# Feed-forward layer with routed low-rank update and threshold-selected column mask

A Trainium2 kernel in raw Bass, and a series of changes to it. Each change is traced through the code, then its result is given.

The kernel splits the float32 operands of its large products into a float32r `_hi` part and a `_lo` remainder, and the tensor engine forms each of these products from three matmuls of those parts. The first four blocks take `wq` and `vt1` in the six slices of `STEPS`: the sync engine loads them, the scalar engine copies the `_hi` parts, the vector engine subtracts to make the `_lo` parts, and the tensor engine accumulates in PSUM banks 4 to 7. Later blocks alternate between the two banks of `BANK_G` and two weight buffers, after which token pairs pass through the router, the softmax selection and the products that make the output. Order between engines comes only from counting semaphores such as `wq_hi_done`, `wq_split`, `g_ready` and `g_evicted`.

## The inputs

The reference program's inputs, by name, type and shape:

~~~text
x: float32 [8, 256, 1024]
itok_B_0_7: int32 [8]
L0_cond_W: float32 [1024, 1024]
L0_cond_Wr: float32 [8, 1024]
L0_cond_A: float32 [8, 16, 1024]
L0_cond_B: float32 [8, 1024, 16]
L0_ffn_weight: float32 [1024, 1024]
L0_ffn_bias: float32 [1024]
L0_ffn_centroids: float32 [64, 1024]
L0_ffn_assignments: int32 [1024]
~~~

## The kernel

This version passes the check below. Parts that the changes do not touch are left out, as marked.

~~~python
from contextlib import ExitStack
import concourse.bass as bass
from concourse import mybir
ALU = mybir.AluOpType
ACT = mybir.ActivationFunctionType
AX_X = mybir.AxisListType.X
F32 = mybir.dt.float32
F32R = mybir.dt.float32r
BF16 = mybir.dt.bfloat16
I32 = mybir.dt.int32
U32 = mybir.dt.uint32
P = 128
HALF = 512
LANG_BIAS = 5.0
SCALING = 2.0
THRESHOLD = 0.01
TEMPERATURE = 0.1
NB, S, D, O, FO = 8, 256, 1024, 1024, 1024
E, R, C = 8, 16, 64
ER = E * R
NT = NB * S // P
NPAIR = NT // 2
KD = D // P
KO = O // P
KG = KD + 1
KH = KD // 2
AW = ER + E
AWG = AW + C
A1 = (HALF - C) // 2
A2 = (HALF - A1) // 2
PIECES = 4
JP = KO // PIECES
NQ = 4
STEPS = [(0, 1), (1, 2), (2, 3), (3, 4), (4, 6), (6, 8)]
R11, R21, R22, T1, T2, T3, T4 = range(7)
S1, S2, S3, S4 = range(4)
ROUTER_STEPS = 11
SOFT_STEPS = 7
WARM_UP = 19
BANK_G = [3, 2]
BANK_AW = [0, 4]
BANK_HGT = 6
BANK_X, BANK_Y, BANK_V, BANK_W = range(4)
def adaln_ffn_kernel(nc, x, xt, ids, w9, wq, awt, v1, v2, bias, assign, out):
    x_t = x.rearrange("b s d -> (b s) d")
    out_t = out.rearrange("b s d -> (b s) d")
    with ExitStack() as ctx:
        def sb(name, shape, dt, stack=ctx):
            return stack.enter_context(nc.sbuf_tensor(name, shape, dt))
        def sb_split(name, shape, stack=ctx):
            with nc.sbuf_tensor(name + "_raw", shape, F32) as raw:
                pass
            return raw, sb(name + "_lo", shape, F32R, stack)
        def sem(name):
            return ctx.enter_context(nc.semaphore(name))
        ident = sb("ident", [P, P], F32)
        gb_hi = sb("gb_hi", [P, C], F32R)
        gb_lo = sb("gb_lo", [P, C], F32R)
        onehot_a = sb("onehot_a", [C, FO], BF16)
        iota8 = sb("iota8", [P, E], F32)
        pidx = sb("pidx", [P, 1], F32)
        lang_bias = sb("lang_bias", [P, NB, E], F32)
        ones_b = sb("ones_b", [P, P], BF16)
        hit_sum = sb("hit_sum", [P, 2, C], F32)
        hit_b = sb("hit_b", [P, 2, C], BF16)
# ... lines 66 to 89 left out
        hgt_all = sb("hgt_all", [P, NT * P], F32)
        gop_raw, gop_lo = sb_split("gop", [P, 7, KH, HALF])
        gop_hi_r = sb("gop_hi_r", [P, 3, KH, HALF], F32R)
        with ExitStack() as first_sweep:
            vt1_raw, vt1_lo = sb_split("vt1", [P, KO, HALF], first_sweep)
            vt1_hi = sb("vt1_hi", [P, KO, HALF], F32R, first_sweep)
        gop_hi_t = sb("gop_hi_t", [P, 4, KH, HALF], F32R)
        gb3_raw, gb3_lo = sb_split("gb3", [P, 3, HALF])
        with ExitStack() as early:
            awt_raw = sb("awt_raw", [P, KD, AW], F32, early)
        gb3_hi = sb("gb3_hi", [P, 3, HALF], F32R)
        with ExitStack() as first_blocks:
            wq_raw, wq_lo = sb_split("wq", [P, KO, NQ * P], first_blocks)
            pad0 = sb("pad0", [P, KO * (4 * A2 - NQ * P)], F32, first_blocks)
            wq_hi = sb("wq_hi", [P, KO, NQ * P], F32R, first_blocks)
        with ExitStack() as sweeps:
            vt2_raw, vt2_lo = sb_split("vt2", [P, KO, 4 * A2], sweeps)
# ... lines 107 to 120 left out
            with ExitStack() as early:
                wraw = [sb(f"wraw{b}", [P, KO, P], F32, early) for b in range(2)]
            xt_hi = [sb(f"xt{b}_hi", [P, KD, P], F32R, sweeps) for b in range(2)]
        sl_s_hi = sb("sl_s_hi", [P, 4, KH, P], F32R)
        sl_s_lo = sb("sl_s_lo", [P, 4, KH, P], F32R)
        u = sb("u", [P, 4, HALF], F32)
        nat = [[sb(f"nat{s}{c}", [P, D], F32) for c in range(2)] if s == 0 else
               [sb(f"nat{s}0", [P, D], F32)] for s in range(2)]
        bias_row = sb("bias_row", [P, FO], F32)
        mask_row = sb("mask_row", [P, FO], BF16)
        hgm_hi = [sb(f"hgm{b}_hi", [P, 2 * P], F32R) for b in range(2)]
        hgm_lo = [sb(f"hgm{b}_lo", [P, 2 * P], F32R) for b in range(2)]
        pad1 = sb("pad1", [P, 2 * KD * AWG - 1024 - 512 - 1024], F32)
        sl_a_hi = sb("sl_a_hi", [P, KD, P], F32R)
        sl_a_lo = sb("sl_a_lo", [P, KD, P], F32R)
        sl_22_hi = sb("sl_22_hi", [P, KH, P], F32R)
        sl_22_lo = sb("sl_22_lo", [P, KH, P], F32R)
        nat[1].append(sb("nat11", [P, D], F32))
        pad2 = sb("pad2", [P, 2, KD, P], F32)
        s_raw = sb("s_raw", [P, 4, KH, P], F32)
        ps = ctx.enter_context(nc.psum_tensor("ps", [P, 8, HALF], F32))
        def ps_aw(n):
            at = BANK_AW[n % 2]
            return ps[:, at:at + 2, :]
        ps_hgt = ps[:, BANK_HGT, 0:2 * P]
        wq_landed = [sem(f"wq_landed{p}") for p in range(len(STEPS))]
        wq_hi_done = sem("wq_hi_done")
        wq_split = sem("wq_split")
        v1_landed = [sem(f"v1_landed{p}") for p in range(len(STEPS))]
        v2_landed = [sem(f"v2_landed{p}") for p in range(PIECES)]
        v1_hi = sem("v1_hi")
        v1_split = sem("v1_split")
        v2_hi = sem("v2_hi")
        v2_split = sem("v2_split")
        awt_landed = sem("awt_landed")
        awt_hi = sem("awt_hi")
        awt_split = sem("awt_split")
        ids_landed = sem("ids_landed")
        assign_landed = sem("assign_landed")
        bias_landed = sem("bias_landed")
        w_landed = [sem(f"w_landed{b}") for b in range(2)]
        w_hi_done = sem("w_hi_done")
        w_split = sem("w_split")
        xt_landed = [sem(f"xt_landed{c}") for c in range(2)]
        xt_hi_done = [sem(f"xt_hi_done{c}") for c in range(2)]
        xt_split = [sem(f"xt_split{c}") for c in range(2)]
        nat_landed = [[sem(f"nat_landed{s}{c}") for c in range(2)] for s in range(2)]
        out_stored = [[sem(f"out_stored{s}{c}") for c in range(2)] for s in range(2)]
        const_ready = sem("const_ready")
        setup_step = sem("setup_step")
        g_ready = sem("g_ready")
        g_evicted = sem("g_evicted")
        cent_split = sem("cent_split")
# ... lines 174 to 228 left out
        def w_count(q):
            return q - NQ + 1
        def bank_of(m):
            return NQ + m if m < NQ else BANK_G[(m + 1) % 2]
        def blocks_before(q):
            return q + 1 if q < KG else KG + 2 * (q - KG) + 2
        def chunk_number(n, c):
            return KG + 2 * n + c + 1
        @block.sync
        def _(sp):
            def flat(tile):
                return tile.rearrange("p k t -> p (k t)")
            def load_w(q):
                b = q % 2
                if q <= KG:
                    if q >= NQ + 2:
                        sp.wait_ge(w_split, w_count(q - 2))
                    sp.dma_start(flat(wraw[b][:]), w9[W9[q]]).then_inc(w_landed[b], 16)
                else:
                    sp.wait_ge(g_ready, blocks_before(q - 2))
                    sp.dma_start(flat(w_in_place[b][:]), w9[W9[q]]).then_inc(w_landed[b], 16)
            def load_xt(c, tile):
                sp.dma_start(flat(xt_raw[c][:]), xt[tile]).then_inc(xt_landed[c], 16)
            def load_first(p):
                j0, j1 = STEPS[p]
                at = slice(j0 * HALF, j1 * HALF)
                sp.dma_start(flat(vt1_raw[:, j0:j1, :]), v1[:, at]).then_inc(v1_landed[p], 16)
                sp.dma_start(flat(wq_raw[:, j0:j1, :]), wq[:, at]).then_inc(wq_landed[p], 16)
            def load_v2(p):
                sp.dma_start(flat(vt2_raw[:, JP * p:JP * p + JP, :]), v2[p]).then_inc(v2_landed[p], 16)
            def load_nat(i, c):
                s = i % 2
                if i >= 2:
                    sp.wait_ge(out_stored[s][c], 16 * (i // 2))
                sp.dma_start(nat[s][c][:], x_t[(2 * i + c) * P:(2 * i + c + 1) * P, :]).then_inc(nat_landed[s][c], 16)
            def store(i, c):
                s = i % 2
                sp.wait_ge(result[c], i + 1)
                sp.dma_start(out_t[(2 * i + c) * P:(2 * i + c + 1) * P, :], nat[s][c][:]).then_inc(out_stored[s][c], 16)
            for p in range(len(STEPS)):
                load_first(p)
            load_w(4)
            load_w(5)
            sp.dma_start(flat(awt_raw[:]), awt).then_inc(awt_landed, 16)
            sp.dma_start(ids_raw[:], ids.partition_broadcast(P)).then_inc(ids_landed, 16)
            sp.dma_start(as_raw[:], assign.partition_broadcast(C)).then_inc(assign_landed, 16)
            load_w(6)
            load_w(7)
            sp.wait_ge(g_ready, NQ)
            for p in range(PIECES):
                load_v2(p)
            load_w(8)
            load_w(9)
            load_xt(0, 0)
# ... lines 283 to 314 left out
            sp.wait_ge(result[0], i + 1)
            at = slice(2 * i * P, (2 * i + 1) * P)
            sp.dma_start(out_t[at, 0:HALF], nat[i % 2][0][:, 0:HALF]).then_inc(out_stored[i % 2][0], 16)
            sp.wait_ge(result[0], i + 2)
            sp.dma_start(out_t[at, HALF:FO], nat[i % 2][0][:, HALF:FO]).then_inc(out_stored[i % 2][0], 16)
            for s in range(2):
                for c in range(2):
                    sp.wait_ge(out_stored[s][c], 16 * (NPAIR // 2 + (s == i % 2 and c == 0)))
        @block.gpsimd
        def _(pool):
            nc.gpsimd.memset(ident[:], 0.0).then_inc(const_ready, 1)
            pool.wait_ge(const_ready, 1)
            nc.gpsimd.affine_select(out=ident[:], in_=ident[:], compare_op=ALU.not_equal, fill=1.0, base=0,
                                    pattern=[[-1, P]], channel_multiplier=1).then_inc(const_ready, 1)
            nc.gpsimd.iota(iota8[:], [[1, E]], base=0, channel_multiplier=0,
                           allow_small_or_imprecise_dtypes=True).then_inc(const_ready, 1)
            nc.gpsimd.iota(pidx[:], [[0, 1]], base=0, channel_multiplier=1,
                           allow_small_or_imprecise_dtypes=True).then_inc(const_ready, 1)
            nc.gpsimd.memset(ones_b[:], 1.0).then_inc(const_ready, 1)
        def raw_of(kb, cols):
            at = slice(R11, T3 + 1, T3) if kb % 2 == 0 else slice(R21, R22 + 1)
            return gop_raw[:, at, kb // 2, cols]
        def chunk_cols(c):
            return slice(A1 + c * A2, A1 + (c + 1) * A2)
        @block.scalar
        def _(act):
            def copy(dst, src):
                return nc.scalar.activation(dst, src, ACT.Copy)
            def split_w(q):
                b = q % 2
                if q >= NQ + 2:
                    act.wait_ge(g_ready, blocks_before(q - 2))
                act.wait_ge(w_landed[b], 16 * ((q - NQ) // 2 + 1))
                copy(w_hi[b][:], (wraw if q <= KG else w_in_place)[b][:]).then_inc(w_hi_done, 1)
            def split_first(p):
                j = slice(*STEPS[p])
                act.wait_ge(v1_landed[p], 16)
                copy(vt1_hi[:, j, :], vt1_raw[:, j, :]).then_inc(v1_hi, 1)
                act.wait_ge(wq_landed[p], 16)
                copy(wq_hi[:, j, :], wq_raw[:, j, :]).then_inc(wq_hi_done, 1)
            def split_v2(p):
                act.wait_ge(v2_landed[p], 16)
                j = slice(JP * p, JP * p + JP)
                copy(vt2_hi[:, j, :], vt2_raw[:, j, :]).then_inc(v2_hi, 1)
            def r_part(jj, cols, number):
                act.wait_ge(g_evicted, number)
                copy(gop_hi_r[:, :, jj, cols], gop_raw[:, 0:3, jj, cols]).then_inc(r_hi, 1)
            def t_part(jj):
                act.wait_ge(t_made, KH + jj + 1)
                copy(gop_hi_t[:, :, jj, :], gop_raw[:, T1:T4 + 1, jj, :]).then_inc(t_hi, 1)
            for p in range(len(STEPS)):
                split_first(p)
            split_w(4)
            split_w(5)
            def split_x(c, n):
                act.wait_ge(xt_landed[c], 16 * (n + 1))
                if n == 0:
                    act.wait_ge(w_split, w_count(KD + c))
                else:
                    act.wait_ge(aw_ready[c], n)
                copy(xt_hi[c][:], xt_raw[c][:]).then_inc(xt_hi_done[c], 1)
            for m in range(KG):
                if m == KD:
                    split_x(0, 0)
                    split_x(1, 0)
                elif m >= NQ:
                    split_w(m + 2)
                act.wait_ge(g_ready, m + 1)
                src = ps[:, bank_of(m), :]
                halves = src[:, 0:2 * A1].rearrange("p (h f) -> p h f", h=2)
                copy(gb3_raw[:, 0:2, 0:A1] if m == 0 else raw_of(m - 1, slice(0, A1)), halves)
                copy(gb_hi[:] if m == 0 else aw_hi[:, m - 1, AW:AWG], src[:, 2 * A1:HALF]).then_inc(g_evicted, 1)
                if NQ <= m < NQ + PIECES:
                    split_v2(m - NQ)
                if m == 3:
                    act.wait_ge(awt_landed, 16)
                    copy(aw_hi[:, :, 0:AW], awt_raw[:]).then_inc(awt_hi, 1)
                if m == KD:
                    split_w(m + 2)
                if m >= 2 and m % 2 == 0:
                    r_part(m // 2 - 1, slice(0, A1), m + 1)
            def evict(n, c):
                act.wait_ge(g_ready, chunk_number(n, c))
                halves = ps[:, BANK_G[c], 0:2 * A2].rearrange("p (h f) -> p h f", h=2)
                copy(raw_of(n, chunk_cols(c)) if n < KD else gb3_raw[:, 0:2, chunk_cols(c)],
                     halves).then_inc(g_evicted, 1)
            def router_exp(n):
                act.wait_ge(router, ROUTER_STEPS * n + 4)
                nc.scalar.activation(e2[:], diff[:], ACT.Exp).then_inc(e2_ready, 1)
            def keep_hgt(n):
                act.wait_ge(hgt_ready, n + 1)
                if n == 0:
                    act.wait_ge(setup_step, 7)
                copy(hgt_all[:, 2 * n * P:(2 * n + 2) * P], ps_hgt).then_inc(hgt_stored, 1)
                if n >= 1:
                    act.wait_ge(logits_ready, n)
                copy(hgt_hi[:], ps_hgt).then_inc(hgt_hi_done, 1)
            def softmax_exp(n):
                act.wait_ge(soft, SOFT_STEPS * n + 2)
                if n >= 1:
                    act.wait_ge(soft, SOFT_STEPS * (n - 1) + 5)
                for c in range(2):
                    nc.scalar.activation(ex[:, c, :], ps_aw(n)[:, c, AW:AWG], ACT.Exp, bias=negb[:, c:c + 1],
                                         scale=1.0 / TEMPERATURE, accum_out=esum[:, c:c + 1]).then_inc(exp_done, 1)
            for n in range(NPAIR):
                if n >= 1:
                    split_x(0, n)
                    if n >= 2 and n % 2 == 0:
                        r_part(n // 2 - 1, slice(A1, HALF), chunk_number(n - 1, 1))
                    elif n >= 2:
                        t_part(n // 2 - 1)
                    router_exp(n - 1)
# ... lines 427 to 434 left out
            def keep(dst, bank, i, free, kept):
                if i >= 1:
                    act.wait_ge(free, i)
                copy(u[:, dst, :], ps[:, 4 * (i % 2) + bank, :]).then_inc(kept, 1)
            def hi_a(i):
                act.wait_ge(xt_landed[0], 16 * (NPAIR + i + 1))
                if i == 0:
                    act.wait_ge(g_ready, blocks_before(2 * KG - 2))
                else:
                    act.wait_ge(l1_used, i)
                copy(sl_a_hi[:], xt_raw[0][:]).then_inc(sa_hi, 1)
            def hi_22(i):
                act.wait_ge(xt_landed[1], 16 * (NPAIR + i + 1))
                if i == 0:
                    act.wait_ge(g_ready, blocks_before(2 * KG - 1))
                else:
                    act.wait_ge(l22_used, i)
                copy(sl_22_hi[:], xt_raw[1][:, 1::2, :]).then_inc(s22_hi, 1)
            def hi_s(i):
                act.wait_ge(s_made, i + 1)
                if i == 0:
                    act.wait_ge(g_ready, blocks_before(2 * KG - 1))
                else:
                    act.wait_ge(w_bank, 2 * i)
                copy(sl_s_hi[:], s_raw[:]).then_inc(ss_hi, 1)
            def hi_hgm(i):
                if i == 0:
                    act.wait_ge(aw_ready[1], NPAIR)
                if i >= 2:
                    act.wait_ge(w_bank, 2 * (i - 1))
                copy(hgm_hi[i % 2][:], hgt_all[:, 2 * i * P:(2 * i + 2) * P]).then_inc(hgm_hi_done, 1)
            hi_a(0)
            r_part(KH - 1, slice(A1, HALF), chunk_number(KD - 1, 1))
            t_part(KH - 1)
            router_exp(NPAIR - 1)
# ... lines 470 to 474 left out
            for i in range(NPAIR):
# ... lines 476 to 478 left out
                if i == 0:
                    act.wait_ge(gbd_made, 1)
                    copy(gb3_hi[:], gb3_raw[:]).then_inc(gb3_hi_done, 1)
                    hi_a(1)
                    softmax_exp(NPAIR - 1)
                elif i + 1 < NPAIR:
                    hi_a(i + 1)
                    hi_22(i + 1)
                    hi_hgm(i + 1)
                act.wait_ge(x_bank, 3 * i + 2)
                keep(1, BANK_X, i, result[0], u2_kept)
                act.wait_ge(w_bank, 2 * i + 1)
                keep(3, BANK_W, i, result[1], p5_kept)
                if i == 0:
                    hi_22(1)
                    hi_hgm(1)
                act.wait_ge(x_bank, 3 * i + 3)
                keep(2, BANK_X, i, result[1], u3_kept)
                if i == 0:
                    act.wait_ge(mask_ready, 1)
                    copy(mask_row[:].rearrange("p (c f) -> p c f", c=2), ps[:, 6:8, :]).then_inc(mask_done, 1)
        @block.vector
        def _(dve):
            def rest(dst, src, hi):
                return nc.vector.tensor_tensor(dst, src, hi.bitcast(F32), ALU.subtract)
            def minus(dst, a, b):
                return nc.vector.tensor_tensor(dst, a, b, ALU.subtract)
            def split_w(q):
                b = q % 2
                dve.wait_ge(w_hi_done, w_count(q))
                rest(w_lo[b][:], (wraw if q <= KG else w_in_place)[b][:], w_hi[b][:]).then_inc(w_split, 1)
            def split_first(p):
                j = slice(*STEPS[p])
                dve.wait_ge(v1_hi, p + 1)
                rest(vt1_lo[:, j, :], vt1_raw[:, j, :], vt1_hi[:, j, :]).then_inc(v1_split, 1)
                dve.wait_ge(wq_hi_done, p + 1)
                rest(wq_lo[:, j, :], wq_raw[:, j, :], wq_hi[:, j, :]).then_inc(wq_split, 1)
            def split_v2(p):
                dve.wait_ge(v2_hi, p + 1)
                j = slice(JP * p, JP * p + JP)
                rest(vt2_lo[:, j, :], vt2_raw[:, j, :], vt2_hi[:, j, :]).then_inc(v2_split, 1)
            def t_sums(k, jj, cols, number):
                g = gop_raw[:, :, jj, cols]
                dve.wait_ge(g_evicted, number)
                minus(g[:, T1, :], g[:, T3, :], g[:, R11, :]).then_inc(t_step, 1)
                dve.wait_ge(t_step, 3 * k + 1)
                minus(g[:, T3, :], g[:, R22, :], g[:, T3, :]).then_inc(t_step, 1)
                minus(g[:, T2, :], g[:, R22, :], g[:, T1, :]).then_inc(t_step, 1)
                dve.wait_ge(t_step, 3 * k + 3)
                minus(g[:, T4, :], g[:, T2, :], g[:, R21, :]).then_inc(t_made, 1)
            def r_rest(k, jj, cols):
                dve.wait_ge(t_made, k + 1)
                dve.wait_ge(r_hi, k + 1)
                rest(gop_lo[:, 0:3, jj, cols], gop_raw[:, 0:3, jj, cols], gop_hi_r[:, :, jj, cols]).then_inc(gop_split, 1)
            def t_rest(jj):
                dve.wait_ge(t_hi, jj + 1)
                rest(gop_lo[:, T1:T4 + 1, jj, :], gop_raw[:, T1:T4 + 1, jj, :], gop_hi_t[:, :, jj, :]).then_inc(gop_split, 1)
            for p in range(len(STEPS)):
                split_first(p)
            split_w(4)
            split_w(5)
            def split_x(c, n):
                dve.wait_ge(xt_hi_done[c], n + 1)
                rest(xt_lo[c][:], xt_raw[c][:], xt_hi[c][:]).then_inc(xt_split[c], 1)
# ... lines 543 to 558 left out
            for m in range(KG):
                if m == KD:
                    split_x(0, 0)
                    split_x(1, 0)
                elif m >= NQ:
                    split_w(m + 2)
                dve.wait_ge(g_evicted, m + 1)
                cent = ps[:, bank_of(m), 2 * A1:HALF]
                if m == 0:
                    rest(gb_lo[:], cent, gb_hi[:]).then_inc(cent_split, 1)
                else:
                    rest(aw_lo[:, m - 1, AW:AWG], cent, aw_hi[:, m - 1, AW:AWG]).then_inc(cent_split, 1)
                if NQ <= m < NQ + PIECES:
                    split_v2(m - NQ)
                if m == 3:
                    dve.wait_ge(awt_hi, 1)
# ... lines 575 to 618 left out
            def split_hgt(n):
                dve.wait_ge(hgt_hi_done, n + 1)
                rest(hgt_lo[:], hgt_all[:, 2 * n * P:(2 * n + 2) * P], hgt_hi[:]).then_inc(hgt_split, 1)
            def softmax_max(n):
                base = SOFT_STEPS * n
                dve.wait_ge(logits_ready, n + 1)
                nc.vector.tensor_reduce(mx[:], ps_aw(n)[:, :, AW:AWG], AX_X, ALU.max).then_inc(soft, 1)
                dve.wait_ge(soft, base + 1)
                nc.vector.tensor_scalar(negb[:], mx[:], -1.0 / TEMPERATURE, None, ALU.mult).then_inc(soft, 1)
            def softmax_hits(n):
                base = SOFT_STEPS * n
                dve.wait_ge(exp_done, 2 * n + 2)
                nc.vector.reciprocal(rsum[:], esum[:]).then_inc(soft, 1)
                dve.wait_ge(soft, base + 3)
                for c in range(2):
                    nc.vector.tensor_scalar(hits[:, c, :], ex[:, c, :], rsum[:, c:c + 1], THRESHOLD,
                                            ALU.mult, ALU.is_gt).then_inc(soft, 1)
                dve.wait_ge(soft, base + 5)
                nc.vector.tensor_reduce(qsel[:, 2 * n:2 * n + 2], hits[:], AX_X, ALU.max).then_inc(soft, 1)
                nc.vector.tensor_tensor(hit_sum[:], hit_sum[:], hits[:], ALU.add).then_inc(soft, 1)
            for n in range(1, NPAIR):
# ... lines 640 to 642 left out
                if n >= 2 and n % 2 == 0:
                    t_sums(KH + jj, jj, slice(A1, HALF), chunk_number(n - 1, 1))
                    r_rest(KH + jj, jj, slice(A1, HALF))
                elif n >= 2:
                    t_rest(jj)
                split_x(1, n)
# ... lines 649 to 652 left out
            def s_sums(i):
                for c in range(2):
                    dve.wait_ge(xt_landed[c], 16 * (NPAIR + i + 1))
                if i >= 1:
                    dve.wait_ge(ss_split, i)
                else:
                    for c in range(2):
                        dve.wait_ge(aw_ready[c], NPAIR)
# ... lines 661 to 668 left out
            def rest_a(i):
                dve.wait_ge(sa_hi, i + 1)
                rest(sl_a_lo[:], xt_raw[0][:], sl_a_hi[:]).then_inc(sa_split, 1)
            def rest_22(i):
                dve.wait_ge(s22_hi, i + 1)
                rest(sl_22_lo[:], xt_raw[1][:, 1::2, :], sl_22_hi[:]).then_inc(s22_split, 1)
            def rest_s(i):
                dve.wait_ge(ss_hi, i + 1)
                rest(sl_s_lo[:], s_raw[:], sl_s_hi[:]).then_inc(ss_split, 1)
            def rest_hgm(i):
                dve.wait_ge(hgm_hi_done, i + 1)
                rest(hgm_lo[i % 2][:], hgt_all[:, 2 * i * P:(2 * i + 2) * P], hgm_hi[i % 2][:]).then_inc(hgm_split, 1)
            t_sums(2 * KH - 1, KH - 1, slice(A1, HALF), chunk_number(KD - 1, 1))
            r_rest(2 * KH - 1, KH - 1, slice(A1, HALF))
            rest_a(0)
            route(NPAIR - 1)
# ... lines 685 to 694 left out
            def bank(i, b):
                return ps[:, 4 * (i % 2) + b, :]
            def add11(i):
                dve.wait_ge(y_bank, i + 1)
                dve.wait_ge(p1_kept, i + 1)
                nc.vector.tensor_tensor(u[:, 0, :], bank(i, BANK_Y), u[:, 0, :], ALU.add).then_inc(sum11, 1)
            def add12(i):
                dve.wait_ge(w_bank, 2 * i + 2)
                dve.wait_ge(u2_kept, i + 1)
                nc.vector.tensor_tensor(u[:, 1, :], bank(i, BANK_W), u[:, 1, :], ALU.add).then_inc(sum12, 1)
            def add22(i):
                dve.wait_ge(p5_kept, i + 1)
                dve.wait_ge(u3_kept, i + 1)
                nc.vector.tensor_tensor(u[:, 3, :], bank(i, BANK_X), u[:, 3, :], ALU.add).then_inc(sum22, 1)
            def add21(i):
                dve.wait_ge(v_bank, i + 1)
                dve.wait_ge(u3_kept, i + 1)
                minus(u[:, 2, :], u[:, 2, :], bank(i, BANK_V)).then_inc(sum21, 1)
            def base(i, c, cols=slice(0, FO)):
                at = nat[i % 2][c][:, cols]
                dve.wait_ge(nat_landed[i % 2][c], 16 * (i // 2 + 1))
                nc.vector.scalar_tensor_tensor(out=at, in0=bias_row[:, cols], scalar=qsel[:, 2 * i + c:2 * i + c + 1],
                                               in1=at, op0=ALU.mult, op1=ALU.add).then_inc(based[c], 1)
            def mask(i, c):
                w = u[:, 2 * c:2 * c + 2, :].rearrange("p h f -> p (h f)")
                first, second = (sum11, sum12) if c == 0 else (sum21, sum22)
                dve.wait_ge(first, i + 1)
                dve.wait_ge(second, i + 1)
                nc.vector.scalar_tensor_tensor(out=w, in0=w, scalar=qsel[:, 2 * i + c:2 * i + c + 1], in1=mask_row[:],
                                               op0=ALU.mult, op1=ALU.mult).then_inc(masked[c], 1)
            def finish(i, c):
                w = u[:, 2 * c:2 * c + 2, :].rearrange("p h f -> p (h f)")
                at = nat[i % 2][c][:]
                dve.wait_ge(masked[c], i + 1)
                dve.wait_ge(based[c], i + 1)
                nc.vector.tensor_tensor(at, w, at, ALU.add).then_inc(result[c], 1)
            softmax_max(NPAIR - 1)
            s_sums(1)
# ... lines 733 to 741 left out
            dve.wait_ge(count_ready, 1)
            nc.vector.tensor_scalar(csel[:], ps[0:C, 7, 0:P], 0.0, None, ALU.is_gt).then_inc(csel_ready, 1)
            add12(0)
            dve.wait_ge(mask_done, 1)
# ... lines 746 to 748 left out
            for i in range(1, NPAIR):
                if i == 1:
# ... lines 751 to 756 left out
                    finish(0, 1)
                else:
                    add22(i - 1)
                    add21(i - 1)
# ... lines 761 to 775 left out
            i = NPAIR - 1
            f1, f2 = slice(0, HALF), slice(HALF, FO)
            at = nat[i % 2][0]
            def mask_last(h, cols, done):
                dve.wait_ge(done, i + 1)
                nc.vector.scalar_tensor_tensor(out=u[:, h, :], in0=u[:, h, :], scalar=qsel[:, 2 * i:2 * i + 1],
                                               in1=mask_row[:, cols], op0=ALU.mult, op1=ALU.mult).then_inc(masked[0], 1)
            def finish_last(h, cols):
                dve.wait_ge(masked[0], i + 1 + h)
                dve.wait_ge(based[0], i + 1)
                nc.vector.tensor_tensor(at[:, cols], u[:, h, :], at[:, cols], ALU.add).then_inc(result[0], 1)
            base(i, 0)
            mask_last(0, f1, sum11)
            base(i, 1)
            finish_last(0, f1)
            add22(i)
            add21(i)
            mask(i, 1)
            finish(i, 1)
            add12(i)
            mask_last(1, f2, sum12)
            finish_last(1, f2)
        @block.tensor
        def _(pe):
            def three(dst, l_hi, l_lo, r_hi, r_lo, start, stop):
                nc.tensor.matmul(dst, l_hi, r_hi, start=start, stop=False, skip_group_check=True)
                nc.tensor.matmul(dst, l_hi, r_lo, start=False, stop=False, skip_group_check=True)
                return nc.tensor.matmul(dst, l_lo, r_hi, start=False, stop=stop, skip_group_check=True)
            pe.wait_ge(const_ready, 2)
            for _ in range(WARM_UP):
                nc.tensor.transpose(ps[:, 0, 0:P], ident[:], ident[:])
            def first(m, left, j, right, start=False, stop=False):
                return nc.tensor.matmul(ps[:, bank_of(m), :], left[:, j, m * P:(m + 1) * P], right[:, j, :],
                                        start=start, stop=stop, skip_group_check=True)
            pe.wait_ge(v1_hi, 1)
            pe.wait_ge(wq_hi_done, 1)
            for m in range(NQ):
                first(m, wq_hi, 0, vt1_hi, start=True)
            pe.wait_ge(v1_split, 1)
            for m in range(NQ):
                first(m, wq_hi, 0, vt1_lo)
            pe.wait_ge(wq_split, 1)
            for m in range(NQ):
                first(m, wq_lo, 0, vt1_hi)
            for p in range(1, len(STEPS)):
                pe.wait_ge(v1_split, p + 1)
                pe.wait_ge(wq_split, p + 1)
                for m in range(NQ):
                    for j in range(*STEPS[p]):
                        first(m, wq_hi, j, vt1_hi)
                        first(m, wq_hi, j, vt1_lo)
                        last = first(m, wq_lo, j, vt1_hi, stop=j == KO - 1)
                    if p == len(STEPS) - 1:
                        last.then_inc(g_ready, 1)
            for m in range(NQ, KG):
                b = m % 2
                if m >= NQ + 2:
                    pe.wait_ge(cent_split, m - 1)
                pe.wait_ge(w_split, w_count(m))
                for j in range(KO):
                    last = three(ps[:, bank_of(m), :], w_hi[b][:, j, :], w_lo[b][:, j, :], vt1_hi[:, j, :], vt1_lo[:, j, :],
                                 j == 0, j == KO - 1)
                last.then_inc(g_ready, 1)
            def chunk(n, c):
# ... lines 840 to 843 left out
                if n == 0:
                    pe.wait_ge(cent_split, KD + c)
                    pe.wait_ge(v2_split, PIECES)
                else:
                    pe.wait_ge(g_evicted, chunk_number(n - 1, c))
                cols = slice(2 * A2 * c, 2 * A2 * (c + 1))
                for j in range(KO):
                    last = three(ps[:, BANK_G[c], 0:2 * A2], w_hi[b][:, j, :], w_lo[b][:, j, :], vt2_hi[:, j, cols],
                                 vt2_lo[:, j, cols], j == 0, j == KO - 1)
                last.then_inc(g_ready, 1)
            def token_product(c, n):
                pe.wait_ge(xt_split[c], n + 1)
                if n == 0:
                    pe.wait_ge(awt_split, 1)
                    pe.wait_ge(cent_split, KG)
                if n >= 2:
                    pe.wait_ge(exp_done, 2 * n - 2)
                for k in range(KD):
                    last = three(ps_aw(n)[:, c, 0:AWG], xt_hi[c][:, k, :], xt_lo[c][:, k, :], aw_hi[:, k, :],
                                 aw_lo[:, k, :], k == 0, k == KD - 1)
                last.then_inc(aw_ready[c], 1)
            def turn_hg(n):
                pe.wait_ge(hg_ready, n + 1)
                if n >= 1:
                    pe.wait_ge(hgt_hi_done, n)
                for c in range(2):
                    last = nc.tensor.transpose(ps_hgt[:, c * P:(c + 1) * P], hg[:, c, :], ident[:])
                last.then_inc(hgt_ready, 1)
            def lora_logits(n):
                pe.wait_ge(hgt_split, n + 1)
                for c in range(2):
                    t = slice(c * P, (c + 1) * P)
                    last = three(ps_aw(n)[:, c, AW:AWG], hgt_hi[:, t], hgt_lo[:, t], gb_hi[:], gb_lo[:], False, True)
                last.then_inc(logits_ready, 1)
# ... lines 878 to 889 left out
            def right(op):
                return (gop_hi_r, op) if op <= R22 else (gop_hi_t, op - T1)
            def product(i, bank, left, op, start, stop=True):
                hi, at = right(op)
                dst = ps[:, 4 * (i % 2) + bank, :]
                for k in range(KH):
                    l_hi, l_lo = left(k)
                    last = three(dst, l_hi, l_lo, hi[:, at, k, :], gop_lo[:, op, k, :], start and k == 0,
                                 stop and k == KH - 1)
                return last
            def lora(i, bank, c, half):
                t = slice(c * P, (c + 1) * P)
                return three(ps[:, 4 * (i % 2) + bank, :], hgm_hi[i % 2][:, t], hgm_lo[i % 2][:, t],
                             gb3_hi[:, half, :], gb3_lo[:, half, :], False, True)
            def l11(k):
                return sl_a_hi[:, 2 * k, :], sl_a_lo[:, 2 * k, :]
            def l12(k):
                return sl_a_hi[:, 2 * k + 1, :], sl_a_lo[:, 2 * k + 1, :]
            def l22(k):
                return sl_22_hi[:, k, :], sl_22_lo[:, k, :]
            def s_of(s):
                return lambda k: (sl_s_hi[:, s, k, :], sl_s_lo[:, s, k, :])
            def hit_counts():
                pe.wait_ge(hit_ready, 1)
                for c in range(2):
                    last = nc.tensor.matmul(ps[0:C, 7, 0:P], hit_b[:, c, :], ones_b[:], start=(c == 0), stop=(c == 1))
                last.then_inc(count_ready, 1)
            def column_mask():
                pe.wait_ge(csel_ready, 1)
                for c in range(2):
                    last = nc.tensor.matmul(ps[:, 6 + c, :], csel[:], onehot_a[:, c * HALF:(c + 1) * HALF],
                                            start=True, stop=True)
                last.then_inc(mask_ready, 1)
            def lora11(i):
                pe.wait_ge(hgm_split, i + 1)
                lora(i, BANK_Y, 0, 0).then_inc(y_bank, 1)
            def lora21(i):
                lora(i, BANK_V, 1, 2).then_inc(v_bank, 1)
# ... lines 928 to 973 left out
_INS = ["x", "xt", "itok_B_0_7", "w9", "wq", "awt", "v1", "v2", "L0_ffn_bias", "L0_ffn_assignments"]
def laid_out(x, A, Wr, W, B, V, cent):
# ... lines 976 to 980 left out
    def turned(v):
        v = v.reshape(v.shape[0], PIECES, JP, P).transpose(1, 3, 2, 0)
        return v.reshape(PIECES, P, -1)
    def both(lo, hi):
        return [V[lo:hi], V[HALF + lo:HALF + hi]]
    v1 = turned(np.concatenate(both(0, A1) + [cent], 0)).transpose(1, 0, 2).reshape(P, KO * HALF)
    v2 = turned(np.concatenate(both(A1, A1 + A2) + both(A1 + A2, HALF), 0))
    w9 = np.concatenate([b, w], 0)
    wq = w9[0:NQ].reshape(NQ, P, KO, P).transpose(1, 2, 0, 3).reshape(P, KO * NQ * P)
    return {"xt": xt, "w9": w9, "wq": wq, "awt": awt, "v1": v1, "v2": v2}
def kernel(**inputs):
    import numpy as np
# ... lines 993 to 999 left out
    for name in _INS:
        a = np.ascontiguousarray(given[name])
        arrays[f"in_{name}"] = a
        args.append(nc.dram_tensor(f"in_{name}", a.shape, mybir.dt.from_np(a.dtype), kind="ExternalInput").ap())
    shape = given["x"].shape
    out = nc.dram_tensor("out_0", shape, F32, kind="ExternalOutput").ap()
# ... lines 1006 to 1009 left out
~~~

## The check

Each version is built for the chip and then run in the instruction-level simulator with its race detector on. The run must end, and the outputs must be finite and agree with the reference within bounds. A version can fail by a data race (a PSUM bank conflict among them), a semaphore race, a deadlock, NaN or inf, wrong values, a read of memory that it has not written, or a refusal by the build. The simulator fills memory that was never written with NaN and refuses most reads of bytes that still belong to an earlier tile.

## Change 1, to the kernel above

~~~diff
--- before.py
+++ after.py
@@ -31,6 +31,7 @@
 PIECES = 4
 JP = KO // PIECES
 NQ = 4
+ACT_LOADS = 2
 STEPS = [(0, 1), (1, 2), (2, 3), (3, 4), (4, 6), (6, 8)]
 R11, R21, R22, T1, T2, T3, T4 = range(7)
 S1, S2, S3, S4 = range(4)
@@ -253,7 +254,8 @@
                 j0, j1 = STEPS[p]
                 at = slice(j0 * HALF, j1 * HALF)
                 sp.dma_start(flat(vt1_raw[:, j0:j1, :]), v1[:, at]).then_inc(v1_landed[p], 16)
-                sp.dma_start(flat(wq_raw[:, j0:j1, :]), wq[:, at]).then_inc(wq_landed[p], 16)
+                if p >= ACT_LOADS:
+                    sp.dma_start(flat(wq_raw[:, j0:j1, :]), wq[:, at]).then_inc(wq_landed[p], 16)
             def load_v2(p):
                 sp.dma_start(flat(vt2_raw[:, JP * p:JP * p + JP, :]), v2[p]).then_inc(v2_landed[p], 16)
             def load_nat(i, c):
@@ -350,8 +352,9 @@
                 j = slice(*STEPS[p])
                 act.wait_ge(v1_landed[p], 16)
                 copy(vt1_hi[:, j, :], vt1_raw[:, j, :]).then_inc(v1_hi, 1)
-                act.wait_ge(wq_landed[p], 16)
-                copy(wq_hi[:, j, :], wq_raw[:, j, :]).then_inc(wq_hi_done, 1)
+                if p >= 1:
+                    act.wait_ge(wq_landed[p], 16)
+                    copy(wq_hi[:, j, :], wq_raw[:, j, :]).then_inc(wq_hi_done, 1)
             def split_v2(p):
                 act.wait_ge(v2_landed[p], 16)
                 j = slice(JP * p, JP * p + JP)
@@ -362,6 +365,10 @@
             def t_part(jj):
                 act.wait_ge(t_made, KH + jj + 1)
                 copy(gop_hi_t[:, :, jj, :], gop_raw[:, T1:T4 + 1, jj, :]).then_inc(t_hi, 1)
+            for p in range(ACT_LOADS):
+                j0, j1 = STEPS[p]
+                nc.scalar.dma_start(wq_raw[:, j0:j1, :].rearrange("p j t -> p (j t)"),
+                                    wq[:, j0 * HALF:j1 * HALF]).then_inc(wq_landed[p], 16)
             for p in range(len(STEPS)):
                 split_first(p)
             split_w(4)
@@ -509,6 +516,9 @@
                 rest(w_lo[b][:], (wraw if q <= KG else w_in_place)[b][:], w_hi[b][:]).then_inc(w_split, 1)
             def split_first(p):
                 j = slice(*STEPS[p])
+                if p == 0:
+                    dve.wait_ge(wq_landed[0], 16)
+                    nc.vector.tensor_copy(wq_hi[:, j, :], wq_raw[:, j, :]).then_inc(wq_hi_done, 1)
                 dve.wait_ge(v1_hi, p + 1)
                 rest(vt1_lo[:, j, :], vt1_raw[:, j, :], vt1_hi[:, j, :]).then_inc(v1_split, 1)
                 dve.wait_ge(wq_hi_done, p + 1)
~~~

The change issues the first two `wq_raw` loads from the scalar engine's queue and moves the step-0 copy into `wq_hi` to the vector engine, which raises `wq_hi_done`. Two things are to be checked: whether every `wq_hi_done` threshold, with two engines incrementing it, implies the slice its waiter reads, and whether each `wq_raw` slice is loaded once and landed before its copy.

The vector engine's `tensor_copy` of `wq_hi` slice 0 raises `wq_hi_done` once. The scalar engine raises it five times, for `p` of 1 to 5, behind `v1_landed[p]` and `wq_landed[p]`; neither wait involves the vector engine. At `p == 0` the vector engine then meets `dve.wait_ge(wq_hi_done, p + 1)`, threshold 1. A count of 1 can come from its own copy or from the scalar engine's step-1 copy, so it does not imply slice 0. `pe.wait_ge(wq_hi_done, 1)` is open in the same way, and `first(m, wq_hi, 0, vt1_hi, start=True)` behind it reads slice 0.

The scalar queue loads steps 0 and 1, and `if p >= ACT_LOADS:` leaves steps 2 to 5 to the sync queue. Each load adds 16 to its own `wq_landed[p]`; the vector engine waits for `wq_landed[0]` and the scalar engine for the other five. Each slice is loaded once and has landed before its copy. The loads hold, but the counter shared by two unordered engines is a semaphore race.

Verdict: it fails with a semaphore race.

Result: the version failed with a semaphore race.

~~~text
SemaphoreRace: Activation (I-252) increments semaphore 106:wq_hi_done from 1 to 2 and is not ordered after DVE (I-723)'s wait for it >= 1, which can be met by DVE (I-719) (incremented it to 1) and also by this update: on hardware the wait may pass after either.
~~~

## Change 2, to the kernel above

~~~diff
--- before.py
+++ after.py
@@ -31,6 +31,7 @@
 PIECES = 4
 JP = KO // PIECES
 NQ = 4
+ACT_LOADS = 2
 STEPS = [(0, 1), (1, 2), (2, 3), (3, 4), (4, 6), (6, 8)]
 R11, R21, R22, T1, T2, T3, T4 = range(7)
 S1, S2, S3, S4 = range(4)
@@ -144,6 +145,7 @@
             return ps[:, at:at + 2, :]
         ps_hgt = ps[:, BANK_HGT, 0:2 * P]
         wq_landed = [sem(f"wq_landed{p}") for p in range(len(STEPS))]
+        wq0_hi = sem("wq0_hi")
         wq_hi_done = sem("wq_hi_done")
         wq_split = sem("wq_split")
         v1_landed = [sem(f"v1_landed{p}") for p in range(len(STEPS))]
@@ -253,7 +255,8 @@
                 j0, j1 = STEPS[p]
                 at = slice(j0 * HALF, j1 * HALF)
                 sp.dma_start(flat(vt1_raw[:, j0:j1, :]), v1[:, at]).then_inc(v1_landed[p], 16)
-                sp.dma_start(flat(wq_raw[:, j0:j1, :]), wq[:, at]).then_inc(wq_landed[p], 16)
+                if p >= ACT_LOADS:
+                    sp.dma_start(flat(wq_raw[:, j0:j1, :]), wq[:, at]).then_inc(wq_landed[p], 16)
             def load_v2(p):
                 sp.dma_start(flat(vt2_raw[:, JP * p:JP * p + JP, :]), v2[p]).then_inc(v2_landed[p], 16)
             def load_nat(i, c):
@@ -350,8 +353,9 @@
                 j = slice(*STEPS[p])
                 act.wait_ge(v1_landed[p], 16)
                 copy(vt1_hi[:, j, :], vt1_raw[:, j, :]).then_inc(v1_hi, 1)
-                act.wait_ge(wq_landed[p], 16)
-                copy(wq_hi[:, j, :], wq_raw[:, j, :]).then_inc(wq_hi_done, 1)
+                if p >= 1:
+                    act.wait_ge(wq_landed[p], 16)
+                    copy(wq_hi[:, j, :], wq_raw[:, j, :]).then_inc(wq_hi_done, 1)
             def split_v2(p):
                 act.wait_ge(v2_landed[p], 16)
                 j = slice(JP * p, JP * p + JP)
@@ -362,6 +366,10 @@
             def t_part(jj):
                 act.wait_ge(t_made, KH + jj + 1)
                 copy(gop_hi_t[:, :, jj, :], gop_raw[:, T1:T4 + 1, jj, :]).then_inc(t_hi, 1)
+            for p in range(ACT_LOADS):
+                j0, j1 = STEPS[p]
+                nc.scalar.dma_start(wq_raw[:, j0:j1, :].rearrange("p j t -> p (j t)"),
+                                    wq[:, j0 * HALF:j1 * HALF]).then_inc(wq_landed[p], 16)
             for p in range(len(STEPS)):
                 split_first(p)
             split_w(4)
@@ -509,6 +517,9 @@
                 rest(w_lo[b][:], (wraw if q <= KG else w_in_place)[b][:], w_hi[b][:]).then_inc(w_split, 1)
             def split_first(p):
                 j = slice(*STEPS[p])
+                if p == 0:
+                    dve.wait_ge(wq_landed[0], 16)
+                    nc.vector.tensor_copy(wq_hi[:, j, :], wq_raw[:, j, :]).then_inc(wq_hi_done, 1)
                 dve.wait_ge(v1_hi, p + 1)
                 rest(vt1_lo[:, j, :], vt1_raw[:, j, :], vt1_hi[:, j, :]).then_inc(v1_split, 1)
                 dve.wait_ge(wq_hi_done, p + 1)
~~~

The change moves two `wq_raw` loads to the scalar engine's queue, has the vector engine make the step-0 `wq_hi` copy and raise `wq_hi_done`, and allocates `wq0_hi`. Two things are to be checked: whether the vector engine's `rest` into `wq_lo` waits for the `wq_hi` slice it subtracts, and whether `pe.wait_ge(wq_hi_done, 1)` guarantees that slice 0 of `wq_hi` is written.

In step 0 the vector engine issues the `tensor_copy` into `wq_hi`, the `rest` into `vt1_lo`, and then the `rest` into `wq_lo` behind `dve.wait_ge(wq_hi_done, p + 1)`, threshold 1. The copy raises `wq_hi_done`, and so does the scalar engine's step-1 copy, which waits only for loads: `v1_landed[0]`, `v1_landed[1]` and `wq_landed[1]`. Either increment meets threshold 1, so the wait is a semaphore race. The Trainium skill, "VectorE: DVE Perf Modes", says that one intervening Vector operation also removed the measured stale read, and the `vt1_lo` subtraction is one; the tensor engine has no such cover.

`pe.wait_ge(wq_hi_done, 1)` stands before four matmuls `first(m, wq_hi, 0, vt1_hi, start=True)`, all reading slice 0. `pe.wait_ge(v1_hi, 1)` covers only `vt1_hi`. If the scalar engine's step 1 ends before the vector copy, the count is 1 with slice 0 unwritten. `wq0_hi` is new in the diff and appears only in its declaration, so it orders nothing.

Verdict: it fails with a semaphore race.

Result: the version failed with a semaphore race.

~~~text
SemaphoreRace: Activation (I-252) increments semaphore 107:wq_hi_done from 1 to 2 and is not ordered after DVE (I-723)'s wait for it >= 1, which can be met by DVE (I-719) (incremented it to 1) and also by this update: on hardware the wait may pass after either.
~~~

## Change 3, to the kernel above

~~~diff
--- before.py
+++ after.py
@@ -31,12 +31,13 @@
 PIECES = 4
 JP = KO // PIECES
 NQ = 4
+ACT_LOADS = 2
 STEPS = [(0, 1), (1, 2), (2, 3), (3, 4), (4, 6), (6, 8)]
 R11, R21, R22, T1, T2, T3, T4 = range(7)
 S1, S2, S3, S4 = range(4)
 ROUTER_STEPS = 11
 SOFT_STEPS = 7
-WARM_UP = 19
+WARM_UP = 15
 BANK_G = [3, 2]
 BANK_AW = [0, 4]
 BANK_HGT = 6
@@ -144,6 +145,7 @@
             return ps[:, at:at + 2, :]
         ps_hgt = ps[:, BANK_HGT, 0:2 * P]
         wq_landed = [sem(f"wq_landed{p}") for p in range(len(STEPS))]
+        wq0_hi = sem("wq0_hi")
         wq_hi_done = sem("wq_hi_done")
         wq_split = sem("wq_split")
         v1_landed = [sem(f"v1_landed{p}") for p in range(len(STEPS))]
@@ -253,7 +255,8 @@
                 j0, j1 = STEPS[p]
                 at = slice(j0 * HALF, j1 * HALF)
                 sp.dma_start(flat(vt1_raw[:, j0:j1, :]), v1[:, at]).then_inc(v1_landed[p], 16)
-                sp.dma_start(flat(wq_raw[:, j0:j1, :]), wq[:, at]).then_inc(wq_landed[p], 16)
+                if p >= ACT_LOADS:
+                    sp.dma_start(flat(wq_raw[:, j0:j1, :]), wq[:, at]).then_inc(wq_landed[p], 16)
             def load_v2(p):
                 sp.dma_start(flat(vt2_raw[:, JP * p:JP * p + JP, :]), v2[p]).then_inc(v2_landed[p], 16)
             def load_nat(i, c):
@@ -350,8 +353,9 @@
                 j = slice(*STEPS[p])
                 act.wait_ge(v1_landed[p], 16)
                 copy(vt1_hi[:, j, :], vt1_raw[:, j, :]).then_inc(v1_hi, 1)
-                act.wait_ge(wq_landed[p], 16)
-                copy(wq_hi[:, j, :], wq_raw[:, j, :]).then_inc(wq_hi_done, 1)
+                if p >= 1:
+                    act.wait_ge(wq_landed[p], 16)
+                    copy(wq_hi[:, j, :], wq_raw[:, j, :]).then_inc(wq_hi_done, 1)
             def split_v2(p):
                 act.wait_ge(v2_landed[p], 16)
                 j = slice(JP * p, JP * p + JP)
@@ -362,6 +366,10 @@
             def t_part(jj):
                 act.wait_ge(t_made, KH + jj + 1)
                 copy(gop_hi_t[:, :, jj, :], gop_raw[:, T1:T4 + 1, jj, :]).then_inc(t_hi, 1)
+            for p in range(ACT_LOADS):
+                j0, j1 = STEPS[p]
+                nc.scalar.dma_start(wq_raw[:, j0:j1, :].rearrange("p j t -> p (j t)"),
+                                    wq[:, j0 * HALF:j1 * HALF]).then_inc(wq_landed[p], 16)
             for p in range(len(STEPS)):
                 split_first(p)
             split_w(4)
@@ -509,9 +517,15 @@
                 rest(w_lo[b][:], (wraw if q <= KG else w_in_place)[b][:], w_hi[b][:]).then_inc(w_split, 1)
             def split_first(p):
                 j = slice(*STEPS[p])
+                if p == 0:
+                    dve.wait_ge(wq_landed[0], 16)
+                    nc.vector.tensor_copy(wq_hi[:, j, :], wq_raw[:, j, :]).then_inc(wq0_hi, 1)
                 dve.wait_ge(v1_hi, p + 1)
                 rest(vt1_lo[:, j, :], vt1_raw[:, j, :], vt1_hi[:, j, :]).then_inc(v1_split, 1)
-                dve.wait_ge(wq_hi_done, p + 1)
+                if p == 0:
+                    dve.wait_ge(wq0_hi, 1)
+                else:
+                    dve.wait_ge(wq_hi_done, p)
                 rest(wq_lo[:, j, :], wq_raw[:, j, :], wq_hi[:, j, :]).then_inc(wq_split, 1)
             def split_v2(p):
                 dve.wait_ge(v2_hi, p + 1)
~~~

The change moves two `wq_raw` loads to the scalar engine's queue, gives the step-0 `wq_hi` copy to the vector engine under `wq0_hi`, renumbers that engine's `wq_hi_done` waits, and shortens the warm-up. Two things are to be checked: whether the tensor engine's first matmuls wait for the copy of `wq_hi` slice 0, and whether `wq_hi_done` at `p` implies step `p`'s copy.

Ahead of its first matmuls the tensor engine waits for `const_ready`, raised by the Pool engine, `v1_hi` at 1, raised by the scalar engine's `vt1_hi` copy, and `wq_hi_done` at 1. The scalar engine raises `wq_hi_done` only under `if p >= 1:`, so its first increment follows the copy of slice 1. Slice 0 is written by the vector engine's `tensor_copy`, which raises `wq0_hi`. `first(m, wq_hi, 0, vt1_hi, start=True)` reads slice 0 for `m` of 0 to 3. None of the three waits reaches the vector engine, and the scalar engine's step 1 does not wait for the vector copy. That read and that write are unordered, which is a data race.

`wq_hi_done` receives five increments, for `p` of 1 to 5. The Trainium skill, "TensorE: Matmul & The Clock Gate", states that the scalar engine's queue is strict FIFO, so increment `p` belongs to step `p`. The vector engine's waits at `p` match. The warm-up transposes write bank 0, while these matmuls write banks 4 to 7.

Verdict: it fails with a data race.

Result: the version failed with a data race.

~~~text
RaceCondition: Single-core race (core 0)
READ(wq_hi) without proper synchronization with prior op WRITE(wq_hi) which is DVE instruction #1, but this READ is only synchronized with DVE instructions through #0.
Prior Instruction I-719 : DVE TensorCopy wait:S[wq_landed0]>=16 out=[dt.float32r@wq_hi_set:[[4096, 128], [1, 512]]] in=[dt.float32@wq_raw_set:[[4096, 128], [1, 512]]]  update:S[wq0_hi]++1
Current Instruction I-1634 :  PE Matmult wait:S[wq_hi_done]>=1 out=[dt.float32@ps_set+2048:[[4096, 128], [1, 512]]] in=[dt.float32r@vt1_hi_set:[[4096, 128], [1, 512]], dt.float32r@wq_hi_set:[[4096, 128], [1, 128]]] start_tensor_calc=True stop_tensor_calc=False tile_size=(128, 128) tile_position=(0, 0) 
~~~

## Change 4, to the kernel above

~~~diff
--- before.py
+++ after.py
@@ -31,12 +31,13 @@
 PIECES = 4
 JP = KO // PIECES
 NQ = 4
+ACT_LOADS = 2
 STEPS = [(0, 1), (1, 2), (2, 3), (3, 4), (4, 6), (6, 8)]
 R11, R21, R22, T1, T2, T3, T4 = range(7)
 S1, S2, S3, S4 = range(4)
 ROUTER_STEPS = 11
 SOFT_STEPS = 7
-WARM_UP = 19
+WARM_UP = 15
 BANK_G = [3, 2]
 BANK_AW = [0, 4]
 BANK_HGT = 6
@@ -144,6 +145,7 @@
             return ps[:, at:at + 2, :]
         ps_hgt = ps[:, BANK_HGT, 0:2 * P]
         wq_landed = [sem(f"wq_landed{p}") for p in range(len(STEPS))]
+        wq0_hi = sem("wq0_hi")
         wq_hi_done = sem("wq_hi_done")
         wq_split = sem("wq_split")
         v1_landed = [sem(f"v1_landed{p}") for p in range(len(STEPS))]
@@ -253,7 +255,8 @@
                 j0, j1 = STEPS[p]
                 at = slice(j0 * HALF, j1 * HALF)
                 sp.dma_start(flat(vt1_raw[:, j0:j1, :]), v1[:, at]).then_inc(v1_landed[p], 16)
-                sp.dma_start(flat(wq_raw[:, j0:j1, :]), wq[:, at]).then_inc(wq_landed[p], 16)
+                if p >= ACT_LOADS:
+                    sp.dma_start(flat(wq_raw[:, j0:j1, :]), wq[:, at]).then_inc(wq_landed[p], 16)
             def load_v2(p):
                 sp.dma_start(flat(vt2_raw[:, JP * p:JP * p + JP, :]), v2[p]).then_inc(v2_landed[p], 16)
             def load_nat(i, c):
@@ -350,8 +353,9 @@
                 j = slice(*STEPS[p])
                 act.wait_ge(v1_landed[p], 16)
                 copy(vt1_hi[:, j, :], vt1_raw[:, j, :]).then_inc(v1_hi, 1)
-                act.wait_ge(wq_landed[p], 16)
-                copy(wq_hi[:, j, :], wq_raw[:, j, :]).then_inc(wq_hi_done, 1)
+                if p >= 1:
+                    act.wait_ge(wq_landed[p], 16)
+                    copy(wq_hi[:, j, :], wq_raw[:, j, :]).then_inc(wq_hi_done, 1)
             def split_v2(p):
                 act.wait_ge(v2_landed[p], 16)
                 j = slice(JP * p, JP * p + JP)
@@ -362,6 +366,10 @@
             def t_part(jj):
                 act.wait_ge(t_made, KH + jj + 1)
                 copy(gop_hi_t[:, :, jj, :], gop_raw[:, T1:T4 + 1, jj, :]).then_inc(t_hi, 1)
+            for p in range(ACT_LOADS):
+                j0, j1 = STEPS[p]
+                nc.scalar.dma_start(wq_raw[:, j0:j1, :].rearrange("p j t -> p (j t)"),
+                                    wq[:, j0 * HALF:j1 * HALF]).then_inc(wq_landed[p], 16)
             for p in range(len(STEPS)):
                 split_first(p)
             split_w(4)
@@ -509,9 +517,15 @@
                 rest(w_lo[b][:], (wraw if q <= KG else w_in_place)[b][:], w_hi[b][:]).then_inc(w_split, 1)
             def split_first(p):
                 j = slice(*STEPS[p])
+                if p == 0:
+                    dve.wait_ge(wq_landed[0], 16)
+                    nc.vector.tensor_copy(wq_hi[:, j, :], wq_raw[:, j, :]).then_inc(wq0_hi, 1)
                 dve.wait_ge(v1_hi, p + 1)
                 rest(vt1_lo[:, j, :], vt1_raw[:, j, :], vt1_hi[:, j, :]).then_inc(v1_split, 1)
-                dve.wait_ge(wq_hi_done, p + 1)
+                if p == 0:
+                    dve.wait_ge(wq0_hi, 1)
+                else:
+                    dve.wait_ge(wq_hi_done, p)
                 rest(wq_lo[:, j, :], wq_raw[:, j, :], wq_hi[:, j, :]).then_inc(wq_split, 1)
             def split_v2(p):
                 dve.wait_ge(v2_hi, p + 1)
@@ -808,7 +822,7 @@
                 return nc.tensor.matmul(ps[:, bank_of(m), :], left[:, j, m * P:(m + 1) * P], right[:, j, :],
                                         start=start, stop=stop, skip_group_check=True)
             pe.wait_ge(v1_hi, 1)
-            pe.wait_ge(wq_hi_done, 1)
+            pe.wait_ge(wq0_hi, 1)
             for m in range(NQ):
                 first(m, wq_hi, 0, vt1_hi, start=True)
             pe.wait_ge(v1_split, 1)
~~~

The change moves two `wq_raw` loads to the scalar engine's queue, has the vector engine make the step-0 `wq_hi` copy under `wq0_hi`, on which the tensor engine waits, and shortens the warm-up. Two things are to be checked: whether every reader of `wq_hi` slice 0 is ordered after that copy, and whether the remaining `wq_hi_done` waits match the scalar engine's increments alone.

Slice 0 of `wq_hi` is written once, by the vector engine's `tensor_copy` behind `wq_landed[0]`, and that copy is `wq0_hi`'s one increment. The step-0 `rest` into `wq_lo` stands behind `dve.wait_ge(wq0_hi, 1)`. On the tensor engine `pe.wait_ge(wq0_hi, 1)` precedes both passes over slice 0, with `vt1_hi` and with `vt1_lo`. With a single increment, threshold 1 has one meaning, so every reader follows the copy.

`wq_hi_done` is raised by the scalar engine five times, for `p` of 1 to 5. The Trainium skill, "TensorE: Matmul & The Clock Gate", gives that engine a strict FIFO queue, so count `p` means that step `p` is copied. The vector engine waits for exactly `p` at those steps, then raises `wq_split`, and the tensor engine's `pe.wait_ge(wq_split, p + 1)` carries the order to its reads. The scalar queue loads steps 0 and 1, the sync queue steps 2 to 5, each under its own `wq_landed[p]`. The 15 warm-up transposes write bank 0; the first blocks use banks 4 to 7.

Verdict: it passes the check.

Result: the version passed the check.

## Change 5, on top of change 4

~~~diff
--- before.py
+++ after.py
@@ -385,16 +385,16 @@
                 if m == KD:
                     split_x(0, 0)
                     split_x(1, 0)
-                elif m >= NQ:
+                else:
                     split_w(m + 2)
                 act.wait_ge(g_ready, m + 1)
-                src = ps[:, bank_of(m), :]
+                src = ps[:, BANK_G[(m + 1) % 2], :]
                 halves = src[:, 0:2 * A1].rearrange("p (h f) -> p h f", h=2)
                 copy(gb3_raw[:, 0:2, 0:A1] if m == 0 else raw_of(m - 1, slice(0, A1)), halves)
                 copy(gb_hi[:] if m == 0 else aw_hi[:, m - 1, AW:AWG], src[:, 2 * A1:HALF]).then_inc(g_evicted, 1)
-                if NQ <= m < NQ + PIECES:
-                    split_v2(m - NQ)
-                if m == 3:
+                if 2 <= m < 2 + PIECES:
+                    split_v2(m - 2)
+                if m == 6:
                     act.wait_ge(awt_landed, 16)
                     copy(aw_hi[:, :, 0:AW], awt_raw[:]).then_inc(awt_hi, 1)
                 if m == KD:
~~~

The change edits the scalar engine's block loop: `split_w` also runs for early blocks, eviction reads `BANK_G` banks, and the `split_v2` and `awt_hi` copies move to other blocks. Two things are to be checked: whether each evicted bank is the one the tensor engine filled for block `m`, and whether the loop's `split_w` and `awt_hi` steps match the vector engine's order and counts.

`bank_of(m)` puts blocks 0 to 3 in banks 4 to 7. The scalar engine now evicts from `BANK_G[(m + 1) % 2]`, which is 2, 3, 2, 3 for those blocks. All four evictions read the wrong bank. In each of these trips, however, `split_w(m + 2)` stands before the eviction, so the next fault is met first.

After `split_w(4)` and `split_w(5)`, trip 0 calls `split_w(2)`. Its buffer is 0, `q >= NQ + 2` is false, and the landing threshold is 16 * ((2 - 4) // 2 + 1) = 0. It rewrites `w_hi[0]` at once, while the vector engine's `split_w(4)` reads `w_hi[0]` for its `rest`. The scalar engine has waited on no vector increment, so this write races with that read.

The `awt_hi` order also closes a circle. The vector engine waits for `awt_hi` at `m == 3` with `cent_split` at 4. The scalar engine raises `awt_hi` at `m == 6`, behind `g_ready` at 7, and the tensor engine's block 6 needs `cent_split` at 5. The race occurs in trip 0, before that.

Verdict: it fails with a data race.

Result: the version failed with a data race.

~~~text
RaceCondition: Single-core race (core 0)
WRITE(w0_hi) without proper synchronization with prior op READ(w0_hi) which is DVE instruction #14, but this WRITE is only synchronized with DVE instructions through #0.
Prior Instruction I-753 : DVE TensorTensor wait:S[w_hi_done]>=1 out=[dt.float32r@w0_lo_set:[[1024, 128], [1, 1024]]] in=[dt.float32@wraw0_set:[[1024, 128], [1, 1024]], dt.float32@w0_hi_set:[[1024, 128], [1, 1024]]] op=AluOpType.subtract  update:S[w_split]++1
Current Instruction I-274 : ACT Activation wait:S[w_landed0]>=0 out=[dt.float32r@w0_hi_set:[[1024, 128], [1, 1024]]] in=[dt.float32@wraw0_set:[[1024, 128], [1, 1024]], 0, 1, 0] func=ActivationFunctionType.Copy  update:S[w_hi_done]++1
~~~
